# Gated cross-attention followed by a ternary-weight gated feed-forward block

A Trainium2 kernel in raw Bass, and a series of changes to it. Each change is traced through the code, then its result is given.

The kernel handles 16 batches in 8 groups of two. Every engine walks the same three lists and keeps only the entries it implements: `PROLOGUE`, then `BODY` for seven loop trips, then `EPILOGUE`. The prologue streams each of 66 weight chunks twice, 132 loads in all, through a ring of five `stage` slots, first to sum absolute values and then to round each weight and store its sign, interleaved with the attention of the first group. Each loop trip runs one group's feed-forward steps while the attention of the next group is woven between them. Counting semaphores order the engines, and `wait_stage_free` keeps a load from overwriting a slot whose last reader has not finished.

## The inputs

The reference program's inputs, by name, type and shape:

~~~text
x: float32 [16, 128, 1024]
ctx_4096: float32 [16, 128, 1024]
g_xattn: float32 [1]
g_ffn: float32 [1]
L0_xattn_Wq: float32 [512, 128]
L0_xattn_Wk: float32 [512, 128]
L0_xattn_Wv: float32 [512, 128]
L0_xattn_Wo: float32 [128, 512]
L0_xattn_bo: float32 [128]
L0_xattn_g: float32 [1, 128, 1]
L0_ffn_w_gate: float32 [2752, 1024]
L0_ffn_w_up: float32 [2752, 1024]
L0_ffn_w_down: float32 [1024, 2752]
~~~

## The kernel

This version passes the check below. Parts that the changes do not touch are left out, as marked.

~~~python
from contextlib import ExitStack
import concourse.bass as bass
from concourse import mybir
ALU = mybir.AluOpType
ACT = mybir.ActivationFunctionType
F32 = mybir.dt.float32
F32R = mybir.dt.float32r
F16 = mybir.dt.float16
F8 = mybir.dt.float8e4
AX_X = mybir.AxisListType.X
RMAX = bass.bass_isa.ReduceOp.max
RADD = bass.bass_isa.ReduceOp.add
P = 128
B, N = 16, 1024
HEADS, DH = 8, 64
HD = HEADS * DH
PAIRS = HD // P
NC = N // P
I = 2752
IC = I // P
TAIL = I - IC * P
GB = 2
T = GB * P
G = B // GB
EPS = 1e-5
Z_SCALE = 2.0 ** 10
I_SCALE = 2.0 ** -5
QR = 4
STAGES = 5
GATE, UP, DOWN = 0, 1, 2
CH = NC * P
class At:
    def __init__(self, reg, mul, add):
        self.reg, self.mul, self.add = reg, mul, add
    def count(self, per, n):
        if self.reg is None:
            return self.add * per + n
        assert self.add * per + n > 0
        return self.reg * (self.mul * per) + (self.add * per + n)
    def rows(self):
        if self.reg is None:
            return bass.ds(self.add * P, P)
        return bass.ds(self.reg * (self.mul * P) + self.add * P, P)
def wait(eng, sem, value):
    if isinstance(value, int) and value <= 0:
        return
    eng.wait_ge(sem, value)
def settle(eng, settled):
    eng.sem_inc(settled, 1)
def attention_slots():
    at = [
        ("load", [0]), ("split_ctx", [1]), ("kcopy", [3, 3, 4, 4, 5, 5, 6, 6]), ("ln1", [3]),
        ("kmax", [7]), ("q32", [7]), ("split_q", [7]), ("split_ctxT", [8]),
        ("norm", [29, 34]), ("ln2", [36]), ("z", [38]), ("y", [26, 31]),
        ("e", [13, 14, 16, 17, 26, 27, 28, 29]), ("kshift", [9, 10, 12, 13]),
        ("qsub", [9, 10, 12, 13, 15, 17, 19, 20]), ("kexp", [10, 11, 13, 14]),
        ("kparts", [c + 11 for c in range(NC)]), ("qsum", [10, 11, 13, 14, 16, 18, 20, 21]),
        ("ksum", [14, 15, 16, 16, 17, 18, 19]), ("cparts", [20]), ("ztotal", [21]), ("mparts", [23]),
        ("kt", [2, 2, 3, 3, 4, 4, 5, 5]), ("tr", [12, 13, 15, 16]), ("ctxk", [c + 12 for c in range(NC)]),
        ("zsum", [20]), ("mprod", [22]), ("outp", [25, 30]),
        ("qt", [8, 9, 11, 12, 14, 16, 18, 19]), ("tr_late", [25, 26, 27, 28]),
    ]
    slots = [[] for _ in range(40)]
    for kind, starts in at:
        for i, slot in enumerate(starts):
            if kind == "tr_late":
                slots[slot].append(("tr", 4 + i))
            else:
                slots[slot].append((kind, i))
    return slots
PRO_SLOTS = 84
LAG = 20
def weave(fill, slots=64):
    one = attention_slots()
    both = [[] for _ in range(slots)]
    for b in range(GB):
        for n, steps in enumerate(one):
            both[n + b * LAG] += [(kind, b, i) for kind, i in steps]
    out, done = [], 0
    for i, f in enumerate(fill):
        out += f
        upto = (i + 1) * slots // len(fill)
        for s in both[done:upto]:
            out += s
        done = upto
    return out
def weight_steps():
    steps, loads = [], []
    def quantise(m):
        for c in range(IC + 1):
            loads.append(("wquant", m, c))
            steps.append([("wquant", m, c)] + ([("wsign", m, c - 1)] if c else []))
        steps[-1].append(("wsign", m, IC))
    for m in (GATE, UP, DOWN):
        for c in range(IC + 1):
            loads.append(("wsum", m, c))
            steps.append([("wsum", m, c)])
        steps[-1].append(("wscale", m))
        if m:
            quantise(m - 1)
    quantise(DOWN)
    return steps, loads
WEIGHT_STEPS, STAGED = weight_steps()
STAGE_OF = {s: n for n, s in enumerate(STAGED)}
SUM_ACT = [c for c in range(IC) if c % 3 != 2]
ROUND = 1.5 * 2.0 ** 23
DOWN_PARTS = 12
DOWN_STEPS = [[[("down", b, s)] for s in range(DOWN_PARTS)] for b in range(GB)]
FFN_STEPS = [[("gu", 0, 0)], [("gu", 0, 1)]]
for _j in range(1, IC):
    FFN_STEPS += [[("gu", _j, 0)], [("inter", _j - 1), ("gu", _j, 1)]]
FFN_STEPS += [[("gu", IC, 0), ("inter", IC - 1)], DOWN_STEPS[0][0] + [("inter", IC)]]
FFN_STEPS += DOWN_STEPS[0][1:] + DOWN_STEPS[1]
GU_END, DOWN0_END = 2 * IC + 1, 2 * IC + 1 + DOWN_PARTS
FFN_STEPS[DOWN0_END] = FFN_STEPS[DOWN0_END] + [("finish", 0), ("reload", 1)]
FFN_STEPS[0] = [("reload", 0)] + FFN_STEPS[0]
FFN_STEPS[-1] = FFN_STEPS[-1] + [("finish", 1)]
ZT_AT = {GU_END + 3: ("zt", 0), len(FFN_STEPS) - 4: ("zt", 1)}
PROLOGUE = [("consts",)] + weave(WEIGHT_STEPS, slots=PRO_SLOTS) + [("zt", 0), ("zt", 1)]
BODY = weave([f + [ZT_AT[i]] if i in ZT_AT else f for i, f in enumerate(FFN_STEPS)])
EPILOGUE = [s for f in FFN_STEPS for s in f]
def run(steps, order, ahead, group):
    for kind, *args in order:
        if kind not in steps:
            continue
        if kind in ("gu", "inter", "down", "reload", "finish"):
            steps[kind](group, *args)
        elif kind == "zt":
            steps[kind](ahead, *args)
        elif kind in ("consts", "wsum", "wscale", "wquant", "wsign"):
            steps[kind](*args)
        else:
            b = At(ahead.reg, ahead.mul * GB, ahead.add * GB + args[0])
            steps[kind](b, *args)
def program(eng, steps):
    run(steps, PROLOGUE, At(None, 0, 0), None)
    with eng.Fori(0, G - 1) as g:
        run(steps, BODY, At(g, 1, 1), At(g, 1, 0))
    run(steps, EPILOGUE, None, At(None, 0, G - 1))
def gated_attention_ffn(nc, x, ctxn, ctxt, wq, wk, wv, wo, bo, gx, g_xattn, g_ffn,
                        gate_w, up_w, down_w, down_tail, ident_in, out):
# ... lines 142 to 145 left out
    x2_dram = nc.dram_tensor("x2_dram", [B * P, N], F32, kind="Internal").ap()
    with ExitStack() as ctx:
        def sb(name, shape, dt=F32):
            return ctx.enter_context(nc.sbuf_tensor(name, shape, dt))
        def overlaid(name, low_name, shape):
            with nc.sbuf_tensor(name, shape, F32) as whole:
                pass
            return whole, sb(low_name, shape, F32R)
        def sem(name):
            return ctx.enter_context(nc.semaphore(name))
        ps = ctx.enter_context(nc.psum_tensor("ps", [P, 8, 512], F32))
        A0, A2, A3 = 4, 6, 7
        ZT_BANKS = ((0, 1), (A2, A0))
# ... lines 159 to 197 left out
        BO, GX, TX, TF, COEF_X, COEF_F, SC = range(7)
# ... lines 199 to 236 left out
        FIRST = 1
        J = IC + 1
        def staged(step):
            n = STAGE_OF[step]
            return n % STAGES, 16 * (n // STAGES + 1) + (16 * tails(n))
        def tails(n):
            return sum(1 for k in range(n % STAGES, n + 1, STAGES)
                       if STAGED[k] == ("wquant", DOWN, IC))
        def stage_view(step):
            kind, m, c = step
            s = staged(step)[0]
            cols = CH if c < IC or m == DOWN else NC * TAIL
            rows = P if c < IC or m != DOWN or kind == "wquant" else TAIL
            return stage[0:rows, s, 0:cols]
        def wait_stage_free(eng, n):
            if n < STAGES:
                return
            kind, m, c = STAGED[n - STAGES]
            if kind == "wquant":
                wait(eng, wq_done, sum(1 for s in STAGED[:n - STAGES + 1] if s[0] == "wquant"))
            elif c in SUM_ACT:
                wait(eng, wsum_act, sum(1 for s in STAGED[:n - STAGES + 1] if s[0] == "wsum" and s[2] in SUM_ACT))
            else:
                wait(eng, wsum_dve, sum(1 for s in STAGED[:n - STAGES + 1] if s[0] == "wsum" and s[2] not in SUM_ACT))
        def mt_psum(rows, s):
            v = ps[rows, A2:A2 + 2, :].rearrange("p a (b h c) -> p (a b) h c", b=2, h=2)
            return v[:, :, s, :]
        block = ctx.enter_context(nc.Block())
        @block.sync
        def _(sp):
            def hold(semaphore, value):
                wait(sp, semaphore, value)
                if not isinstance(value, int):
                    settle(sp, settled)
            pending = list(range(len(STAGED)))
            def load_stage():
                n = pending.pop(0)
                kind, m, c = step = STAGED[n]
                s = n % STAGES
                wait_stage_free(sp, n)
                if m == DOWN and c == IC:
                    sp.dma_start(stage[0:TAIL, s, :], down_tail).then_inc(s_load_w[s], 16)
                    if kind == "wquant":
                        sp.dma_start(stage[TAIL:P, s, :], down_tail).then_inc(s_load_w[s], 16)
                else:
                    src = (gate_w, up_w, down_w)[m]
                    v = stage_view(step)
                    sp.dma_start(v, src[:, c * CH:c * CH + v.shape[1]]).then_inc(s_load_w[s], 16)
            def consts():
                for hf in range(2):
                    sp.sem_inc(out_stored[hf], FIRST)
                sp.dma_start(kT[:, 0, :], wq).then_inc(s_attw, 16)
                sp.dma_start(kT[:, 1, :], wk).then_inc(s_attw, 16)
                sp.dma_start(kT[0:DH, 2:4, :].rearrange("p a b -> p (a b)"), wv).then_inc(s_attw, 16)
                sp.dma_start(kT[0:DH, 4:6, :].rearrange("p a b -> p (a b)"), wo).then_inc(s_attw, 16)
                sp.dma_start(ident[:, :], ident_in).then_inc(s_small, 16)
                for col, src in ((BO, bo), (GX, gx), (TX, g_xattn), (TF, g_ffn)):
                    sp.dma_start(small[:, col:col + 1], src).then_inc(s_small, 16)
                for _ in range(STAGES - 2):
                    load_stage()
            def load(bt, b, _):
                hold(qt_ready, bt.count(8, 0))
                sp.dma_start(raw[:, :], ctx_rows[bt.rows(), :]).then_inc(ctx_in, 16)
                hold(z_hi_s, bt.count(1, -1))
                hold(z_lo_s, bt.count(1, -1))
                sp.dma_start(xb_ring[:, b, :], x_rows[bt.rows(), :]).then_inc(x_in, 16)
                hold(ctxk_done, bt.count(8, 0))
                sp.dma_start(rawT[:, :], ctxt_rows[bt.rows(), :]).then_inc(ctxT_in, 16)
            def after_norm(bt, b, hf):
                if hf == 1:
                    hold(x2_ready, bt.count(2, 2))
                    sp.dma_start(x2_dram[bt.rows(), :], xb_ring[:, b, :]).then_inc(x2_stored, 16)
            def reload(group, b):
                bt = At(group.reg, group.mul * GB, group.add * GB + b)
                sp.wait_ge(wpart, 3)
                for hf in range(2):
                    hold(out_stored[hf], group.count(32, FIRST + 16 * b))
                    if b == 0 and hf == 0:
                        hold(x2_stored, bt.count(16, 16 * GB))
                    sp.dma_start(fin[:, hf, :], x2_dram[bt.rows(), hf * 512:hf * 512 + 512]).then_inc(x2_back[hf], 16)
            def finish(group, b):
                bt = At(group.reg, group.mul * GB, group.add * GB + b)
                for hf in range(2):
                    hold(fin_ready, group.count(4, FIRST + 2 * b + hf + 1))
                    sp.dma_start(out_rows[bt.rows(), hf * 512:hf * 512 + 512], fin[:, hf, :]).then_inc(out_stored[hf], 16)
            def staged_step(*_):
                if pending:
                    load_stage()
            program(sp, {"consts": consts, "load": load, "norm": after_norm, "reload": reload,
                         "finish": finish, "wsum": staged_step, "wquant": staged_step})
            sp.wait_ge(x2_stored, 16 * B)
            sp.wait_ge(out_stored[0], FIRST + 32 * G)
            sp.wait_ge(out_stored[1], FIRST + 32 * G)
        @block.tensor
        def _(pe):
            def three(out_ap, a_h, a_l, b_h, b_l, start, stop):
                nc.tensor.matmul(out_ap, a_h, b_h, start=start, stop=False)
                nc.tensor.matmul(out_ap, a_h, b_l, start=False, stop=False)
                return nc.tensor.matmul(out_ap, a_l, b_h, start=False, stop=stop)
            def consts():
                pe.sem_inc(down_ready, FIRST)
                pe.wait_ge(s_attw, 64)
                for h in range(HEADS):
                    lhs = kT[0:DH, 2 + h // 4, (h % 4) * P:(h % 4) * P + P]
                    rhs = kT[0:DH, 4 + h // 4, (h % 4) * P:(h % 4) * P + P]
                    last = nc.tensor.matmul(ps[:, A0 + h // 4, (h % 4) * P:(h % 4) * P + P], lhs, rhs,
                                            start=True, stop=True)
                last.then_inc(a_ready, 1)
            def kt(bt, b, c):
# ... lines 346 to 351 left out
                if c < 2:
                    wait(pe, q_shifted, bt.count(8, c - 1))
                    if b == 0:
                        wait(pe, zt_lo, At(bt.reg, bt.mul // GB, bt.add // GB).count(2, 0))
                else:
                    wait(pe, kt_copied, bt.count(8, c - 1))
# ... lines 358 to 371 left out
            def tr(bt, b, c):
                wait(pe, q_prob, bt.count(8, c + 1))
                wait(pe, e_lo, bt.count(8, c))
                if c == 0 and b == 0:
                    wait(pe, zt_hi, At(bt.reg, bt.mul // GB, bt.add // GB).count(2, 0))
                if c == 4:
                    wait(pe, m_scaled, bt.count(2, 2))
# ... lines 379 to 404 left out
            def mprod(bt, b, _):
                wait(pe, cc_hi, bt.count(1, 1))
                wait(pe, cc_lo, bt.count(1, 1))
                wait(pe, k_rec, bt.count(1, 1))
                for p in range(PAIRS):
                    s = slice(p * P, p * P + P)
                    last = three(ps[:, A2 + p // 2, (p % 2) * 256:(p % 2) * 256 + 256],
                                 cc_hi_b[:, s], cc_lo_b[:, s],
                                 a_hi[:, 2 * p:2 * p + 2, :], a_lo[:, 2 * p:2 * p + 2, :], True, True)
                last.then_inc(m_ready, 1)
            def outp(bt, b, hf):
# ... lines 416 to 426 left out
                last.then_inc(out_ready, 1)
            def zt(nxt, b):
                for s, z in enumerate((z_hi, z_lo)):
                    if b == 0:
                        wait(pe, id16, 1)
                        wait(pe, inter32, nxt.count(J, 0))
                    elif s == 0:
                        wait(pe, e_lo, nxt.count(16, 16))
                        wait(pe, e_hi, nxt.count(16, 16))
                    else:
                        wait(pe, q_shifted, nxt.count(16, 16))
                    wait(pe, (z_hi_s, z_lo_s)[s], nxt.count(2, b + 1))
                    flat = ps[:, ZT_BANKS[b][s], :].bitcast(F16)
                    for k in range(NC):
                        last = nc.tensor.transpose(flat[:, k * P:k * P + P], z[:, b, k * P:k * P + P],
                                                   ident16[:, :])
                    last.then_inc(zt_ready, 1)
            def gu(grp, j, s):
                if j == 0 and s == 0:
                    wait(pe, zt_hi, grp.count(2, 2))
                    wait(pe, zt_lo, grp.count(2, 2))
                    wait(pe, wq_done, 3 * (IC + 1))
                if s == 0:
                    if j < 2:
# ... lines 451 to 461 left out
            def down(grp, b, part):
# ... lines 463 to 465 left out
                for u in range(part * total // DOWN_PARTS, (part + 1) * total // DOWN_PARTS):
# ... lines 467 to 481 left out
                    for hf in range(2):
                        mm = nc.tensor.matmul(ps[:, bank + hf, :], lhs, w_dn[:, j, hf * 512:hf * 512 + 512],
                                              start=(u == 0), stop=(u == total - 1))
                        if u == total - 1:
                            mm.then_inc(down_ready, 1)
            program(pe, {"consts": consts, "kt": kt, "qt": qt, "tr": tr, "ctxk": ctxk, "zsum": zsum, "mprod": mprod,
                         "outp": outp, "zt": zt, "gu": gu, "down": down})
        @block.scalar
        def _(act):
            def copy(out_ap, in_ap, scale=1.0):
                return nc.scalar.activation(out_ap, in_ap, ACT.Copy, scale=scale)
            def consts():
                act.wait_ge(s_attw, 64)
                copy(wq_hi[:, :], kT[:, 0, :]).then_inc(attw_hi, 1)
# ... lines 496 to 500 left out
                nc.scalar.activation(small[:, TX:TF + 1], small[:, TX:TF + 1], ACT.Tanh).then_inc(tanh_done, 1)
                copy(ident16[:, :], ident[:, :]).then_inc(id16, 1)
            def wsum(m, c):
                if c not in SUM_ACT:
                    return
                s, n = staged(("wsum", m, c))
                act.wait_ge(s_load_w[s], n)
                act.wait_ge(wsum_zero, 1)
                done = m * len(SUM_ACT) + SUM_ACT.index(c)
                if done:
                    act.wait_ge(wsum_act, done)
                v = stage_view(("wsum", m, c))
                nc.scalar.activation(ps[:, 2:4, :].rearrange("p a c -> p (a c)"), v, ACT.Abs,
                                     accum_out=absum[:, m, c:c + 1]).then_inc(wsum_act, 1)
            def wsign(m, c):
                act.wait_ge(w_rounded, m * (IC + 1) + c + 1)
                act.wait_ge(round_set, 1)
                v = stage_view(("wquant", m, c))
                if m == DOWN:
                    dst = w_dn[:, c, :]
                elif c < IC:
                    dst = w_gu[:, 2 * c + m, :, :].rearrange("p k i -> p (k i)")
                else:
                    dst = w_gu[:, 2 * IC, :, m * TAIL:m * TAIL + TAIL]
                    v = v.rearrange("p (k i) -> p k i", k=NC)
                nc.scalar.activation(dst, v, ACT.Sign, bias=minus_round, saturate=False).then_inc(wq_done, 1)
            def split_ctx(bt, b, _):
                wait(act, ctx_in, bt.count(16, 16))
                wait(act, qt_ready, bt.count(8, 0))
                copy(in_hi[:, :], raw[:, :]).then_inc(c_hi, 1)
            def split_ctxT(bt, b, _):
                wait(act, ctxT_in, bt.count(16, 16))
                wait(act, ctxk_done, bt.count(8, 0))
                copy(ct_hi[:, :], rawT[:, :]).then_inc(ct_hi_s, 1)
            def kcopy(bt, b, c):
                wait(act, kt_ready, bt.count(8, c + 1))
                if c == 0:
                    wait(act, ksum_step, bt.count(7, 0))
                    wait(act, k_lo, bt.count(8, 0))
                    wait(act, k_hi, bt.count(8, 0))
                    wait(act, attw_lo, 2)
                copy(kT[:, c, :], ps[:, A0 + c % 2, :]).then_inc(kt_copied, 1)
            def split_q(bt, b, _):
                wait(act, q32, bt.count(1, 1))
                wait(act, kt_ready, bt.count(8, 8))
                copy(in_hi[:, :], raw[:, :]).then_inc(q_hi, 1)
            def kexp(bt, b, i):
                wait(act, k_shifted, bt.count(4, i + 1))
                v = kT[:, 2 * i:2 * i + 2, :].rearrange("p a c -> p (a c)")
                nc.scalar.activation(v, v, ACT.Exp).then_inc(k_exp, 1)
            def kparts(bt, b, c):
                wait(act, k_exp, bt.count(4, c // 2 + 1))
                wait(act, ctxk_done, bt.count(8, c - 1))
                if c == 0:
                    wait(act, m_ready, bt.count(1, 0))
                copy(k_hi_b[:, c % 2, :], kT[:, c, :]).then_inc(k_hi, 1)
            def cparts(bt, b, _):
                wait(act, ctxk_done, bt.count(8, 8))
                copy(cc_hi_b, ps[:, A3, :]).then_inc(cc_hi, 1)
            def mparts(bt, b, _):
                for s in range(2):
                    wait(act, m_scaled, bt.count(2, s + 1))
                    wait(act, out_ready, bt.count(2, 0))
                    r = slice(s * DH, s * DH + DH)
                    copy(mt_hi_b[r, :, :], m32[r, :, :]).then_inc(mt_hi, 1)
            def qsub(bt, b, c):
                wait(act, q_shifted, bt.count(8, c + 1))
                nc.scalar.activation(qs[:, c % QR, :], qs[:, c % QR, :], ACT.Exp).then_inc(q_exp, 1)
            def e(bt, b, c):
                wait(act, tr_ready, bt.count(8, c + 1))
                if c % 4 == 0:
                    wait(act, out_ready, bt.count(2, c // 4))
                o = (c % 4) * P
                copy(e_hi_b[:, :, o:o + P], ps[:, A2, :].rearrange("p (a c) -> p a c", a=PAIRS)).then_inc(e_hi, 1)
            def y_(bt, b, hf):
                wait(act, out_ready, bt.count(2, hf + 1))
                wait(act, x2_ready, bt.count(2, hf))
                wait(act, s_small, 80)
                nc.scalar.activation(y[:, :], ps[:, A3, :], ACT.Identity, bias=small[:, BO:BO + 1],
                                     scale=DH ** -0.5).then_inc(y_ready, 1)
                nc.scalar.activation(sq[:, :], ps[:, A3, :], ACT.Square, bias=small[:, BO:BO + 1],
                                     scale=DH ** -0.5).then_inc(sq_ready, 1)
            def norm(bt, b, hf):
                wait(act, sqsum, bt.count(2, hf + 1))
                nc.scalar.activation(sq[:, :], sq[:, :], ACT.Sqrt).then_inc(rs_ready, 1)
            def z(bt, b, _):
                wait(act, z32, bt.count(1, 1))
                wait(act, zt_ready, At(bt.reg, bt.mul // GB, bt.add // GB).count(4, 2 * b - 2))
                copy(z_hi[:, b, :], xb_ring[:, b, :]).then_inc(z_hi_s, 1)
            def zt(nxt, b):
                wait(act, gu_ready, nxt.count(J, 0))
                wait(act, zt_ready, nxt.count(4, 2 * b + 1))
                copy(zT[:, 0, :, b * P:b * P + P],
                     ps[:, ZT_BANKS[b][0], :].bitcast(F16).rearrange("p (k t) -> p k t", k=NC)).then_inc(zt_hi, 1)
            def inter_(grp, j):
                wait(act, gu_ready, grp.count(J, j + 1))
                wait(act, inter_lo, grp.count(J, FIRST + max(j - 1, 0)))
                if j < IC:
                    copy(gate[:, j % 2, :], ps[:, j % 2, 0:T], 1 / Z_SCALE).then_inc(gate_copied, 1)
                else:
                    copy(gate[0:TAIL, j % 2, :], ps[TAIL:2 * TAIL, j % 2, 0:T], 1 / Z_SCALE).then_inc(gate_copied, 1)
                if j:
                    inter_high(grp, j - 1)
                if j == IC:
                    inter_high(grp, j)
            def inter_high(grp, j):
                wait(act, inter32, grp.count(J, j + 1))
                if j == 0:
                    wait(act, down_ready, grp.count(4, FIRST))
                if j < IC:
                    copy(inter[:, j, 0, :], gate[:, j % 2, :]).then_inc(inter_hi, 1)
                else:
                    copy(inter_tail[0:TAIL, :], gate[0:TAIL, j % 2, :]).then_inc(inter_hi, 1)
            program(act, {"consts": consts, "wsum": wsum, "wsign": wsign, "split_ctx": split_ctx, "split_ctxT": split_ctxT,
                          "kcopy": kcopy, "split_q": split_q, "kexp": kexp, "kparts": kparts, "cparts": cparts,
                          "mparts": mparts, "qsub": qsub, "e": e, "y": y_, "norm": norm, "z": z, "zt": zt,
                          "inter": inter_})
        @block.vector
        def _(dve):
            def minus(out_ap, a, b_ap):
                return nc.vector.tensor_tensor(out_ap, a, b_ap, ALU.subtract)
            def consts():
                dve.sem_inc(fin_ready, FIRST)
                dve.sem_inc(inter_lo, FIRST)
                nc.vector.memset(absum[:, :, :], 0.0).then_inc(wsum_zero, 1)
                dve.wait_ge(attw_hi, 2)
                minus(wq_lo[:, :], kT[:, 0, :], wq_hi[:, :]).then_inc(attw_lo, 1)
                minus(wk_lo[:, :], kT[:, 1, :], wk_hi[:, :]).then_inc(attw_lo, 1)
                dve.wait_ge(a_hi_s, 1)
                minus(a_lo[:, :, :].rearrange("p h o -> p (h o)"),
                      ps[:, A0:A0 + 2, :].rearrange("p a c -> p (a c)"),
                      a_hi[:, :, :].rearrange("p h o -> p (h o)")).then_inc(a_lo_s, 1)
                dve.wait_ge(tanh_done, 1)
                nc.vector.scalar_tensor_tensor(out=small[:, COEF_X:COEF_X + 1], in0=small[:, GX:GX + 1],
                                               scalar=float(P) ** 0.5, in1=small[:, TX:TX + 1], op0=ALU.mult,
                                               op1=ALU.mult).then_inc(coef_x, 1)
            def wsum(m, c):
                if c in SUM_ACT:
                    return
                step = ("wsum", m, c)
                s, n = staged(step)
                dve.wait_ge(s_load_w[s], n)
                if m == 0:
                    dve.wait_ge(wsum_zero, 1)
                v = stage_view(step)
                nc.vector.tensor_reduce(absum[0:v.shape[0], m, c:c + 1], v, AX_X, ALU.add,
                                        apply_absolute_value=True).then_inc(wsum_dve, 1)
            def wscale(m):
                dve.wait_ge(wsum_act, (m + 1) * len(SUM_ACT))
                dve.wait_ge(wsum_dve, (m + 1) * (IC + 1 - len(SUM_ACT)))
                nc.vector.tensor_reduce(wtot[:, m:m + 1], absum[:, m, :], AX_X, ALU.add).then_inc(wpart, 1)
                dve.wait_ge(wall, m + 1)
                nc.vector.tensor_scalar(wthr[:, m, 0:1], wtot[:, m:m + 1], 1.0 / (I * N), None,
                                        ALU.mult).then_inc(wthr_done, 1)
                dve.wait_ge(wthr_done, 3 * m + 1)
                nc.vector.tensor_scalar(wthr[:, m, 1:2], wthr[:, m, 0:1], EPS, None,
                                        ALU.add).then_inc(wthr_done, 1)
                dve.wait_ge(wthr_done, 3 * m + 2)
                nc.vector.reciprocal(wthr[:, m, 2:3], wthr[:, m, 1:2]).then_inc(wthr_done, 1)
                if m == DOWN:
                    dve.wait_ge(wthr_done, 9)
# ... lines 662 to 665 left out
                    nc.vector.scalar_tensor_tensor(out=small[:, COEF_F:COEF_F + 1], in0=small[:, SC:SC + 1],
                                                   scalar=small[:, TF:TF + 1], in1=wthr[:, DOWN, 0:1],
                                                   op0=ALU.mult, op1=ALU.mult).then_inc(coef_f, 1)
            def wquant(m, c):
                step = ("wquant", m, c)
                s, n = staged(step)
                dve.wait_ge(s_load_w[s], n)
                dve.wait_ge(wthr_done, 3 * m + 3)
                v = stage_view(step)
                nc.vector.tensor_scalar(v, v, wthr[:, m, 2:3], ROUND, ALU.mult, ALU.add).then_inc(w_rounded, 1)
            def split_ctx(bt, b, _):
                wait(dve, c_hi, bt.count(1, 1))
                minus(in_lo[:, :], raw[:, :], in_hi[:, :]).then_inc(c_lo, 1)
            def split_ctxT(bt, b, _):
                wait(dve, ct_hi_s, bt.count(1, 1))
                minus(ct_lo[:, :], rawT[:, :], ct_hi[:, :]).then_inc(ct_lo_s, 1)
            def row_stats(done, bt, b, m):
                for h in range(2):
                    nc.vector.bn_stats(stats[:, h, :], xb_ring[:, b, h * 512:h * 512 + 512]).then_inc(done, 1)
                wait(dve, done, bt.count(4, 2))
                settle(dve, settled)
                nc.vector.bn_aggr(m[:, 0:2], stats[:, :, :].rearrange("p a b -> p (a b)")).then_inc(done, 1)
                wait(dve, done, bt.count(4, 3))
                nc.vector.tensor_scalar(m[:, 2:3], m[:, 1:2], EPS, None, ALU.add).then_inc(done, 1)
            def ln1_(bt, b, _):
                wait(dve, x_in, bt.count(16, 16))
                wait(dve, q32, bt.count(1, 0))
                row_stats(ln1, bt, b, mv)
            def q32_(bt, b, _):
                wait(dve, rstd1, bt.count(1, 1))
                wait(dve, kt_ready, bt.count(8, 8))
                nc.vector.tensor_scalar(raw[:, :], xb_ring[:, b, :], mv[:, 0:1], mv[:, 3:4], ALU.subtract,
                                        ALU.mult).then_inc(q32, 1)
            def split_q(bt, b, _):
                wait(dve, q_hi, bt.count(1, 1))
                minus(in_lo[:, :], raw[:, :], in_hi[:, :]).then_inc(q_lo, 1)
            def kcopy(bt, b, c):
                if c == 0:
                    return
                wait(dve, kt_copied, bt.count(8, c + 1))
                if c == 1:
                    wait(dve, z_ready, bt.count(1, 0))
                else:
                    wait(dve, kmax_step, bt.count(7, c - 1))
                nc.vector.tensor_tensor(kstat[:, :], kT[:, 0, :] if c == 1 else kstat[:, :], kT[:, c, :],
                                        ALU.max).then_inc(kmax_step, 1)
            def kparts(bt, b, c):
                wait(dve, k_hi, bt.count(8, c + 1))
                wait(dve, ctxk_done, bt.count(8, c - 1))
                minus(k_lo_b[:, c % 2, :], kT[:, c, :], k_hi_b[:, c % 2, :]).then_inc(k_lo, 1)
            def ztotal(bt, b, _):
                wait(dve, z_ready, bt.count(1, 1))
                wait(dve, m_scaled, bt.count(2, 0))
                nc.vector.reciprocal(k_rec_b, ps[:, A2, 0:PAIRS]).then_inc(k_rec, 1)
            def cparts(bt, b, _):
                wait(dve, cc_hi, bt.count(1, 1))
                minus(cc_lo_b, ps[:, A3, :], cc_hi_b).then_inc(cc_lo, 1)
            def mparts(bt, b, _):
                wait(dve, m_ready, bt.count(1, 1))
                wait(dve, out_ready, bt.count(2, 0))
                for s in range(2):
                    r = slice(s * DH, s * DH + DH)
                    wait(dve, k_rec, bt.count(1, 1))
                    nc.vector.tensor_tensor(m32[r, :, :], mt_psum(r, s),
                                            k_rec_b[r, :].unsqueeze(2).broadcast_to([DH, PAIRS, P]),
                                            ALU.mult).then_inc(m_scaled, 1)
                for s in range(2):
                    r = slice(s * DH, s * DH + DH)
                    wait(dve, mt_hi, bt.count(2, s + 1))
                    minus(mt_lo_b[r, :, :], m32[r, :, :], mt_hi_b[r, :, :]).then_inc(mt_lo, 1)
            def per_head(ap):
                return ap.rearrange("p (h d) -> p h d", h=HEADS)
            def spread(ap):
                return ap.unsqueeze(2).broadcast_to([P, HEADS, DH])
            def qsub(bt, b, c):
                wait(dve, qt_ready, bt.count(8, c + 1))
                t = ps[:, A0 + c % 2, :]
                nc.vector.tensor_reduce(q_stat[:, c % QR, 0, :], per_head(t), AX_X, ALU.max).then_inc(q_max, 1)
                wait(dve, q_max, bt.count(8, c + 1))
                wait(dve, tr_ready, bt.count(8, c - QR + 1))
                nc.vector.tensor_tensor(per_head(qs[:, c % QR, :]), per_head(t), spread(q_stat[:, c % QR, 0, :]),
                                        ALU.subtract).then_inc(q_shifted, 1)
            def qsum(bt, b, c):
                wait(dve, q_exp, bt.count(8, c + 1))
                nc.vector.tensor_reduce(q_stat[:, c % QR, 1, :], per_head(qs[:, c % QR, :]), AX_X,
                                        ALU.add).then_inc(q_sum, 1)
                wait(dve, q_sum, bt.count(8, c + 1))
                wait(dve, q_prob, bt.count(8, c - QR + 1))
                nc.vector.reciprocal(q_stat[:, c % QR, 1, :], q_stat[:, c % QR, 1, :]).then_inc(q_rec, 1)
            def e(bt, b, c):
                wait(dve, e_hi, bt.count(8, c + 1))
                o = (c % 4) * P
                minus(e_lo_b[:, :, o:o + P], ps[:, A2, :].rearrange("p (a c) -> p a c", a=PAIRS),
                      e_hi_b[:, :, o:o + P]).then_inc(e_lo, 1)
            def norm(bt, b, hf):
                wait(dve, rs_ready, bt.count(2, hf + 1))
                nc.vector.tensor_scalar(sq[:, :], sq[:, :], 1e-12, None, ALU.max).then_inc(rs_guarded, 1)
                wait(dve, rs_guarded, bt.count(2, hf + 1))
                nc.vector.reciprocal(sq[:, :], sq[:, :]).then_inc(rs_inverse, 1)
                wait(dve, rs_inverse, bt.count(2, hf + 1))
                wait(dve, y_ready, bt.count(2, hf + 1))
# ... lines 767 to 773 left out
            def ln2_(bt, b, _):
                wait(dve, x2_ready, bt.count(2, 2))
                wait(dve, z32, bt.count(1, 0))
                row_stats(ln2, bt, b, mv2)
            def z(bt, b, _):
                wait(dve, rstd2, bt.count(1, 1))
                nc.vector.tensor_scalar(mv2[:, 2:3], mv2[:, 3:4], Z_SCALE, None, ALU.mult).then_inc(z_rstd, 1)
                wait(dve, z_rstd, bt.count(1, 1))
                wait(dve, x2_stored, bt.count(16, 16))
                v = xb_ring[:, b, :]
                nc.vector.tensor_scalar(v, v, mv2[:, 0:1], mv2[:, 2:3], ALU.subtract,
                                        ALU.mult).then_inc(z32, 1)
                wait(dve, z_hi_s, bt.count(1, 1))
                minus(z_lo[:, b, :], v, z_hi[:, b, :]).then_inc(z_lo_s, 1)
            def zt(nxt, b):
                wait(dve, gu_ready, nxt.count(J, 0))
                wait(dve, zt_ready, nxt.count(4, 2 * b + 2))
                nc.vector.tensor_copy(zT[:, 1, :, b * P:b * P + P],
                                      ps[:, ZT_BANKS[b][1], :].bitcast(F16).rearrange("p (k t) -> p k t", k=NC)
                                      ).then_inc(zt_lo, 1)
            def inter_(grp, j):
                wait(dve, gate_copied, grp.count(J, j + 1))
                r = slice(0, P if j < IC else TAIL)
                other = ps[r, j % 2, T:2 * T] if j < IC else ps[r, j % 2, 0:T]
                nc.vector.scalar_tensor_tensor(out=gate[r, j % 2, :], in0=other, scalar=I_SCALE / Z_SCALE,
                                               in1=gate[r, j % 2, :], op0=ALU.mult,
                                               op1=ALU.mult).then_inc(inter32, 1)
                if j:
                    inter_low(grp, j - 1)
                if j == IC:
                    inter_low(grp, j)
            def inter_low(grp, j):
                wait(dve, inter_hi, grp.count(J, j + 1))
                if j < IC:
                    minus(inter[:, j, 1, :], gate[:, j % 2, :], inter[:, j, 0, :]).then_inc(inter_lo, 1)
                else:
                    minus(inter_tail[TAIL:2 * TAIL, :], gate[0:TAIL, j % 2, :],
                          inter_tail[0:TAIL, :]).then_inc(inter_lo, 1)
            def finish(grp, b):
                for hf in range(2):
                    wait(dve, down_ready, grp.count(4, FIRST + 2 * b + hf + 1))
                    wait(dve, x2_back[hf], grp.count(32, 16 * b + 16))
                    wait(dve, coef_f, 2)
                    nc.vector.scalar_tensor_tensor(out=fin[:, hf, :], in0=ps[:, (2 if b == 0 else 0) + hf, :],
                                                   scalar=small[:, COEF_F:COEF_F + 1], in1=fin[:, hf, :],
                                                   op0=ALU.mult, op1=ALU.add).then_inc(fin_ready, 1)
            program(dve, {"consts": consts, "wsum": wsum, "wscale": wscale, "wquant": wquant,
                          "split_ctx": split_ctx, "split_ctxT": split_ctxT, "ln1": ln1_,
                          "q32": q32_, "kcopy": kcopy, "split_q": split_q, "kparts": kparts, "ztotal": ztotal,
                          "cparts": cparts, "mparts": mparts, "qsub": qsub, "qsum": qsum, "e": e, "norm": norm,
                          "ln2": ln2_, "z": z, "zt": zt, "inter": inter_, "finish": finish})
        @block.gpsimd
        def _(pool):
            def consts():
                nc.gpsimd.memset(neg_half[:, :], -0.5).then_inc(started, 1)
                nc.gpsimd.memset(ones[:, :], 1.0).then_inc(started, 1)
                nc.gpsimd.memset(minus_round[:, :], -ROUND).then_inc(round_set, 1)
            def rstd(bt, stat, m, done):
                wait(pool, started, 2)
                wait(pool, stat, bt.count(4, 4))
                nc.gpsimd.tensor_tensor(m[:, 3:4], m[:, 2:3], neg_half[:, :], ALU.pow).then_inc(done, 1)
            def ln1_(bt, b, _):
                rstd(bt, ln1, mv, rstd1)
            def ln2_(bt, b, _):
                rstd(bt, ln2, mv2, rstd2)
            def wscale(m):
                pool.wait_ge(wpart, m + 1)
                nc.gpsimd.partition_all_reduce(wtot[:, m:m + 1], wtot[:, m:m + 1], P, RADD).then_inc(wall, 1)
            def kmax(bt, b, _):
                wait(pool, kmax_step, bt.count(7, 7))
                settle(pool, settled)
                nc.gpsimd.partition_all_reduce(kstat[:, :], kstat[:, :], P, RMAX).then_inc(kmax_all, 1)
            def kshift(bt, b, i):
                wait(pool, kmax_all, bt.count(1, 1))
                v = kT[:, 2 * i:2 * i + 2, :]
                nc.gpsimd.tensor_tensor(v, v, kstat[:, :].unsqueeze(1).broadcast_to([P, 2, HD]),
                                        ALU.subtract).then_inc(k_shifted, 1)
            def ksum(bt, b, i):
                wait(pool, k_exp, bt.count(4, (i + 1) // 2 + 1))
                if i == 0:
                    wait(pool, k_shifted, bt.count(4, 4))
                else:
                    wait(pool, ksum_step, bt.count(7, i))
                nc.gpsimd.tensor_tensor(kstat[:, :], kT[:, 0, :] if i == 0 else kstat[:, :], kT[:, i + 1, :],
                                        ALU.add).then_inc(ksum_step, 1)
            def qsum(bt, b, c):
                wait(pool, q_rec, bt.count(8, c + 1))
                v = qs[:, c % QR, :].rearrange("p (h d) -> p h d", h=HEADS)
                nc.gpsimd.tensor_tensor(v, v, q_stat[:, c % QR, 1, :].unsqueeze(2).broadcast_to([P, HEADS, DH]),
                                        ALU.mult).then_inc(q_prob, 1)
            def y_(bt, b, hf):
                wait(pool, sq_ready, bt.count(2, hf + 1))
                settle(pool, settled)
                nc.gpsimd.partition_all_reduce(sq[:, :], sq[:, :], P, RADD).then_inc(sqsum, 1)
            program(pool, {"consts": consts, "ln1": ln1_, "ln2": ln2_, "wscale": wscale, "kmax": kmax, "kshift": kshift, "ksum": ksum, "qsum": qsum,
                           "y": y_})
def kernel(**inputs):
# ... lines 871 to 875 left out
    def chunked(w):
        t = w.T.reshape(NC, P, I).transpose(1, 0, 2)
        full = t[:, :, :IC * P].reshape(P, NC, IC, P).transpose(0, 2, 1, 3).reshape(P, IC * CH)
        return np.concatenate([full, t[:, :, IC * P:].reshape(P, NC * TAIL)], axis=1)
# ... lines 880 to 899 left out
    args = [nc.dram_tensor(k, v.shape, mybir.dt.from_np(v.dtype), kind="ExternalInput").ap()
            for k, v in arrays.items()]
    args.append(nc.dram_tensor("out", (B, P, N), F32, kind="ExternalOutput").ap())
# ... lines 903 to 906 left out
~~~

## The check

Each version is built for the chip and then run in the instruction-level simulator with its race detector on. The run must end, and the outputs must be finite and agree with the reference within bounds. A version can fail by a data race (a PSUM bank conflict among them), a semaphore race, a deadlock, NaN or inf, wrong values, a read of memory that it has not written, or a refusal by the build. The simulator fills memory that was never written with NaN and refuses most reads of bytes that still belong to an earlier tile.

## Change 1, to the kernel above

~~~diff
--- before.py
+++ after.py
@@ -68,7 +68,6 @@
             else:
                 slots[slot].append((kind, i))
     return slots
-PRO_SLOTS = 84
 LAG = 20
 def weave(fill, slots=64):
     one = attention_slots()
@@ -116,7 +115,7 @@
 FFN_STEPS[0] = [("reload", 0)] + FFN_STEPS[0]
 FFN_STEPS[-1] = FFN_STEPS[-1] + [("finish", 1)]
 ZT_AT = {GU_END + 3: ("zt", 0), len(FFN_STEPS) - 4: ("zt", 1)}
-PROLOGUE = [("consts",)] + weave(WEIGHT_STEPS, slots=PRO_SLOTS) + [("zt", 0), ("zt", 1)]
+PROLOGUE = [("consts",)] + weave(WEIGHT_STEPS) + [("zt", 0), ("zt", 1)]
 BODY = weave([f + [ZT_AT[i]] if i in ZT_AT else f for i, f in enumerate(FFN_STEPS)])
 EPILOGUE = [s for f in FFN_STEPS for s in f]
 def run(steps, order, ahead, group):
@@ -716,7 +715,7 @@
             def ztotal(bt, b, _):
                 wait(dve, z_ready, bt.count(1, 1))
                 wait(dve, m_scaled, bt.count(2, 0))
-                nc.vector.reciprocal(k_rec_b, ps[:, A2, 0:PAIRS]).then_inc(k_rec, 1)
+                nc.vector.reciprocal(k_rec_b[:, :], ps[:, A2, 0:PAIRS]).then_inc(k_rec, 1)
             def cparts(bt, b, _):
                 wait(dve, cc_hi, bt.count(1, 1))
                 minus(cc_lo_b, ps[:, A3, :], cc_hi_b).then_inc(cc_lo, 1)
@@ -787,6 +786,8 @@
                 minus(z_lo[:, b, :], v, z_hi[:, b, :]).then_inc(z_lo_s, 1)
             def zt(nxt, b):
                 wait(dve, gu_ready, nxt.count(J, 0))
+                if nxt.reg is None:
+                    dve.wait_ge(wq_done, 3 * (IC + 1))
                 wait(dve, zt_ready, nxt.count(4, 2 * b + 2))
                 nc.vector.tensor_copy(zT[:, 1, :, b * P:b * P + P],
                                       ps[:, ZT_BANKS[b][1], :].bitcast(F16).rearrange("p (k t) -> p k t", k=NC)
~~~

The prologue's `weave` now uses its default 64 slots, `ztotal` slices `k_rec_b` explicitly, and the vector engine's `zt` waits on `wq_done` in the prologue. Two things are to be checked: whether every wait in the 64-slot prologue order is met by work no engine queues behind it, and whether `wq_done` reaches `3 * (IC + 1)` without anything that follows the vector engine's prologue `zt`.

`attention_slots` uses offsets 0 to 38, and `LAG = 20` places the second batch at 20 to 58, so 64 slots hold both. All engines filter one list, and `upto = (i + 1) * slots // len(fill)` only decides between which attention slots the 132 weight steps fall. SP issues load k + 3 at step k, and `wait_stage_free` then asks for `STAGED[k - 2]`: its `wsum` is in step k − 2, or its `wsign` is in step k − 1 or earlier. The second `load`, in slot 20, asks for 8 `qt_ready` and 8 `ctxk_done`; those entries end in slot 19. These waits look back in the list. The printed waits of `wsum`, `wscale`, `wquant` and `wsign` name counts raised by loads, `consts` or weight steps, and fewer slots move no attention entry earlier among the weight steps, so the other waits keep their producers ahead as in the passing kernel.

`wsign` raises `wq_done` once for 22 chunks of three matrices, 66 in all, which is `3 * (IC + 1)`. Those entries, the `wquant` entries behind `w_rounded`, and all 132 loads precede `("zt", 0)` in `PROLOGUE`, so none needs DVE's `zt`. In the loop `nxt` is `At(g, 1, 1)`, and the wait is skipped. `k_rec_b[:, :]` names the whole two-dimensional operand that `mparts` reads as `k_rec_b[r, :]`.

Verdict: it passes the check.

Result: the version passed the check.

## Change 2, to the kernel above

~~~diff
--- before.py
+++ after.py
@@ -68,7 +68,6 @@
             else:
                 slots[slot].append((kind, i))
     return slots
-PRO_SLOTS = 84
 LAG = 20
 def weave(fill, slots=64):
     one = attention_slots()
@@ -85,12 +84,14 @@
         done = upto
     return out
 def weight_steps():
-    steps, loads = [], []
+    steps, loads, quants = [], [], []
     def quantise(m):
         for c in range(IC + 1):
             loads.append(("wquant", m, c))
-            steps.append([("wquant", m, c)] + ([("wsign", m, c - 1)] if c else []))
-        steps[-1].append(("wsign", m, IC))
+            quants.append((m, c))
+            steps.append([("wquant", m, c)])
+            if len(quants) > 2:
+                steps[-1].append(("wsign",) + quants[-3])
     for m in (GATE, UP, DOWN):
         for c in range(IC + 1):
             loads.append(("wsum", m, c))
@@ -99,8 +100,8 @@
         if m:
             quantise(m - 1)
     quantise(DOWN)
-    return steps, loads
-WEIGHT_STEPS, STAGED = weight_steps()
+    return steps + [[("wsign",) + q for q in quants[-2:]]], loads, quants
+WEIGHT_STEPS, STAGED, QUANTS = weight_steps()
 STAGE_OF = {s: n for n, s in enumerate(STAGED)}
 SUM_ACT = [c for c in range(IC) if c % 3 != 2]
 ROUND = 1.5 * 2.0 ** 23
@@ -116,7 +117,7 @@
 FFN_STEPS[0] = [("reload", 0)] + FFN_STEPS[0]
 FFN_STEPS[-1] = FFN_STEPS[-1] + [("finish", 1)]
 ZT_AT = {GU_END + 3: ("zt", 0), len(FFN_STEPS) - 4: ("zt", 1)}
-PROLOGUE = [("consts",)] + weave(WEIGHT_STEPS, slots=PRO_SLOTS) + [("zt", 0), ("zt", 1)]
+PROLOGUE = [("consts",)] + weave(WEIGHT_STEPS) + [("zt", 0), ("zt", 1)]
 BODY = weave([f + [ZT_AT[i]] if i in ZT_AT else f for i, f in enumerate(FFN_STEPS)])
 EPILOGUE = [s for f in FFN_STEPS for s in f]
 def run(steps, order, ahead, group):
@@ -292,7 +293,7 @@
                 sp.dma_start(ident[:, :], ident_in).then_inc(s_small, 16)
                 for col, src in ((BO, bo), (GX, gx), (TX, g_xattn), (TF, g_ffn)):
                     sp.dma_start(small[:, col:col + 1], src).then_inc(s_small, 16)
-                for _ in range(STAGES - 2):
+                for _ in range(STAGES - 1):
                     load_stage()
             def load(bt, b, _):
                 hold(qt_ready, bt.count(8, 0))
@@ -513,7 +514,7 @@
                 nc.scalar.activation(ps[:, 2:4, :].rearrange("p a c -> p (a c)"), v, ACT.Abs,
                                      accum_out=absum[:, m, c:c + 1]).then_inc(wsum_act, 1)
             def wsign(m, c):
-                act.wait_ge(w_rounded, m * (IC + 1) + c + 1)
+                act.wait_ge(w_rounded, QUANTS.index((m, c)) + 1)
                 act.wait_ge(round_set, 1)
                 v = stage_view(("wquant", m, c))
                 if m == DOWN:
@@ -640,7 +641,7 @@
                 step = ("wsum", m, c)
                 s, n = staged(step)
                 dve.wait_ge(s_load_w[s], n)
-                if m == 0:
+                if m == 0 and c == 1:
                     dve.wait_ge(wsum_zero, 1)
                 v = stage_view(step)
                 nc.vector.tensor_reduce(absum[0:v.shape[0], m, c:c + 1], v, AX_X, ALU.add,
~~~

Each `wsign` but the last two now runs two quantised chunks after its `wquant`, the prologue uses 64 slots, four stages are preloaded, and the vector `wsum` tests `c == 1` before waiting on `wsum_zero`. Two things are to be checked: whether `absum`'s memset is ordered before the vector engine's first `wsum` write, and whether every `wq_done` count `wait_stage_free` needs comes from a `wsign` ahead of ACT's `wsum` on that load.

DVE's `consts` runs `nc.vector.memset(absum[:, :, :], 0.0).then_inc(wsum_zero, 1)` over all 3 × 22 columns. `SUM_ACT` holds 0 and 1 but not 2, so DVE's `wsum` returns for c = 0 and 1 and first writes at c = 2. The test `m == 0 and c == 1` is never true there, and that `tensor_reduce` waits only on `s_load_w[2]`, a DMA count. The waits between the two writes name `attw_hi`, `a_hi_s` and `tanh_done`, not `wsum_zero`. Both write column 2 unordered: a data race. Four Vector operations lie between, and the Trainium skill's page "VectorE: DVE Perf Modes" measured one as clearing a stale same-engine read, so wrong values on the chip do not follow; the detector still asks for a wait that covers the memset, or an explicit drain.

Counting steps from 0, SP at step 65 issues load 69, into the slot of GATE chunk 20, and needs `wq_done` 21. That chunk's `wsign` now stands in step 88. ACT reaches `wsum` of DOWN chunk 3 in step 69, waits for load 69, and leaves `wq_done` at 20. This second fault is a deadlock, but the race comes first, at step 2.

Verdict: it fails with a data race.

Result: the version failed with a data race.

~~~text
RaceCondition: Single-core race (core 0)
WRITE(fin) without proper synchronization with prior op WRITE(fin) which is DVE instruction #1, but this WRITE is only synchronized with DVE instructions through #0.
Prior Instruction I-4758 : DVE Memset out=[dt.float32@fin_set:[[1024, 128], [1, 66]]] mode=Const constant=0  update:S[wsum_zero]++1
Current Instruction I-4767 : DVE TensorReduce wait:S[s_stage2]>=16 out=[dt.float32@fin_set+2:[[1024, 128], [1, 1]]] in=[dt.float32@inter_buf_set+2048:[[5504, 128], [1, 1024]]] op=AluOpType.add axis=AxisListType.X apply_absolute_value=True  update:S[wsum_dve]++1
~~~

## Change 3, to the kernel above

~~~diff
--- before.py
+++ after.py
@@ -68,7 +68,6 @@
             else:
                 slots[slot].append((kind, i))
     return slots
-PRO_SLOTS = 84
 LAG = 20
 def weave(fill, slots=64):
     one = attention_slots()
@@ -85,7 +84,7 @@
         done = upto
     return out
 def weight_steps():
-    steps, loads = [], []
+    steps, loads, quants = [], [], []
     def quantise(m):
         for c in range(IC + 1):
             loads.append(("wquant", m, c))
@@ -116,7 +115,7 @@
 FFN_STEPS[0] = [("reload", 0)] + FFN_STEPS[0]
 FFN_STEPS[-1] = FFN_STEPS[-1] + [("finish", 1)]
 ZT_AT = {GU_END + 3: ("zt", 0), len(FFN_STEPS) - 4: ("zt", 1)}
-PROLOGUE = [("consts",)] + weave(WEIGHT_STEPS, slots=PRO_SLOTS) + [("zt", 0), ("zt", 1)]
+PROLOGUE = [("consts",)] + weave(WEIGHT_STEPS) + [("zt", 0), ("zt", 1)]
 BODY = weave([f + [ZT_AT[i]] if i in ZT_AT else f for i, f in enumerate(FFN_STEPS)])
 EPILOGUE = [s for f in FFN_STEPS for s in f]
 def run(steps, order, ahead, group):
~~~

The prologue's `weave` drops `PRO_SLOTS` for its default 64 slots, and `weight_steps` gains a local list `quants`. Two things are to be checked: whether `weight_steps` still returns exactly what `WEIGHT_STEPS, STAGED` unpack, and whether 64 slots hold every attention step of both `b` in an order where no wait depends on work queued behind it.

`weight_steps` binds three empty lists on its first line, and `quantise` appends only to `loads` and `steps`. Its last line is still `return steps, loads`, two values for `WEIGHT_STEPS, STAGED`. Both keep 132 entries, so `STAGE_OF` and the slot counts of `staged` stand.

The last attention offset is 38 for `z`, and `LAG = 20` moves the second batch's to 58, below 64. At i = 131, `upto` is 132 * 64 // 132 = 64, so every slot is emitted. Within a slot, each batch's entries follow the order of `at`: in slot 3 `kcopy` 0 and 1 come ahead of `kt` 2, which needs one `kt_copied`. The second batch's `kt` 0 and 1, in slot 22, need 7 and 8 `q_shifted`, and the first batch's eighth `qsub` is in slot 20.

SP issues load k + 3 at weight step k and waits for `STAGED[k - 2]`, consumed by a `wsum` in step k − 2 or a `wsign` no later than step k − 1. `wsum`, `wquant` and `wsign` wait on counts raised by loads, `consts` or weight steps, so moving them among attention slots queues no producer of theirs behind its consumer. Each attention slot follows at least as many weight steps as it did with 84 slots, so no attention entry gets ahead of a weight step it used to follow.

Verdict: it passes the check.

Result: the version passed the check.

## Change 4, on top of change 3

~~~diff
--- before.py
+++ after.py
@@ -84,7 +84,7 @@
         done = upto
     return out
 def weight_steps():
-    steps, loads, quants = [], [], []
+    steps, loads = [], []
     def quantise(m):
         for c in range(IC + 1):
             loads.append(("wquant", m, c))
@@ -291,7 +291,7 @@
                 sp.dma_start(ident[:, :], ident_in).then_inc(s_small, 16)
                 for col, src in ((BO, bo), (GX, gx), (TX, g_xattn), (TF, g_ffn)):
                     sp.dma_start(small[:, col:col + 1], src).then_inc(s_small, 16)
-                for _ in range(STAGES - 2):
+                for _ in range(STAGES - 1):
                     load_stage()
             def load(bt, b, _):
                 hold(qt_ready, bt.count(8, 0))
~~~

The unused list `quants` is removed, and the sync engine's `consts` issues four stage loads ahead instead of three. Two things are to be checked: whether each `wq_done`, `wsum_act` or `wsum_dve` count that `wait_stage_free` awaits one step sooner can be reached without a later load, and whether each `stage` slot's last reader has finished before the earlier-issued `load_stage` overwrites it.

With four loads in `consts`, SP at weight step k, counted from 0, issues load k + 4 and waits for `STAGED[k - 1]`. A `wsum` there is consumed in step k − 1. A `wquant` there has its `wsign` in step k − 1 when c = 21, otherwise in step k. The tightest case at a phase change is step 65: load 69 asks for `wq_done` 21, from the `wsign` of GATE chunk 20 in that same step. ACT gets there having used loads up to 65 at most, and that `wsign` needs `w_rounded` 21 from DVE's step 64, whose load went out at step 60. ACT's `wsum` that needs load 69 is in step 69, behind that `wsign`.

Loads 0 to 4 fill five different slots. Load 5, at step 1, awaits `wsum_act` 1. Each awaited count spans `STAGED[:n - STAGES + 1]`, whose last entry is the slot's previous holder. `wsum_act`, `wsum_dve` and `wq_done` are attached to that holder's last reader, the Sign activation for a `wquant`. The Trainium skill's page "PSUM — Partial Sum Buffer" says such updates fire on completion, from strict FIFO queues.

Verdict: it passes the check.

Result: the version passed the check.
